# Two residual LayerNorm-ReLU graph convolution layers sharing one adjacency matrix

A Trainium2 kernel in raw Bass, and a series of changes to it. Each change is traced through the code, then its result is given.

Apart from the row-sum matmuls, the kernel splits each matmul operand into an fp32r high part, written by `scalar`, and a residual, written by `vector` or `gpsimd`. `tensor` adds three partial products per block in PSUM. The first phase normalizes 16 row tiles of `x`, transposes them and multiplies by the weight, which sits in `nat[:, 1, :]` until the adjacency needs that buffer. Layer one then loads adjacency rows into the two halves of `nat`, transposes them on `vector` into `tr`, stores them in `adj_t_blocks`, and gathers row and column sums for the degrees. Layer two adds the adjacency to its transpose in units, scales by the inverse root degree, and multiplies by the kept blocks. Every engine runs its own stream, and counting semaphores order them.

## The reference

~~~python
import numpy as np
import jax
import jax.numpy as jnp
def _softmax(x, axis=-1):
    return jax.nn.softmax(x, axis=axis)
def _gelu(x):
    return jax.nn.gelu(x, approximate=True)
def _silu(x):
    return jax.nn.silu(x)
def _sigmoid(x):
    return jax.nn.sigmoid(x)
def _layernorm(x, axis=-1, eps=1e-05):
    m = jnp.mean(x, axis=axis, keepdims=True)
    v = jnp.var(x, axis=axis, keepdims=True)
    return (x - m) / jnp.sqrt(v + eps)
def _scatter_add(tgt, idx, src, axis=0):
    return tgt.at[idx].add(src)
def _segment_sum(src, seg, n):
    return jax.ops.segment_sum(src, seg, n)
kernel_name = 'mk_adj_preln_d2_adj_r2_7664bc'
def setup_inputs(seed: int=0):
    np.random.seed(seed)
    _w = jnp.asarray
    def _rec_inputs():
        import jax
        import jax.numpy as jnp
        _gk = jax.random.key(seed)
        x = 7.22e-05 + 1 * jax.random.normal(jax.random.fold_in(_gk, 1), (2048, 512), jnp.float32)
        _a = jax.random.bernoulli(jax.random.fold_in(_gk, 2), 0.0078125, (2048, 2048))
        _a = jnp.logical_or(_a, jnp.swapaxes(_a, -1, -2))
        _a = jnp.logical_or(_a, jnp.eye(2048, dtype=bool))
        _af = _a.astype(jnp.float32)
        _af = _af * jax.random.uniform(jax.random.fold_in(_gk, 3), (2048, 2048), jnp.float32, 0.05, 1)
        adj = _af
        return (x, adj)
    x, adj = _rec_inputs()
    def _L0_gnn_setup():
        import jax, jax.numpy as jnp
        import numpy as np
        N = 4096
        IN_FEATURES = 512
        OUT_FEATURES = 512
        key = jax.random.key(seed)
        k_x, k_adj, k_w, k_b = jax.random.split(key, 4)
        x = jax.random.normal(k_x, (N, IN_FEATURES), dtype=jnp.float32)
        adj = jax.random.uniform(k_adj, (N, N), dtype=jnp.float32)
        stdv = 1.0 / np.sqrt(OUT_FEATURES)
        weight = jax.random.uniform(k_w, (IN_FEATURES, OUT_FEATURES), dtype=jnp.float32, minval=-stdv, maxval=stdv)
        bias = jax.random.uniform(k_b, (OUT_FEATURES,), dtype=jnp.float32, minval=-stdv, maxval=stdv)
        return {'x': x, 'adj': adj, 'weight': weight, 'bias': bias}
    _L0_gnn_all = _L0_gnn_setup()
    _L0_gnn_in = {k: v for k, v in _L0_gnn_all.items() if k in ('weight', 'bias')}
    del _L0_gnn_all
    def _L1_gnn_setup():
        import jax, jax.numpy as jnp
        import numpy as np
        N = 4096
        D = 512
        def adjacent_mat(adj):
            adj = adj + jnp.eye(adj.shape[0], dtype=adj.dtype)
            deg = jnp.sum(adj, axis=1)
            dinv = jnp.where(deg > 0, deg ** (-0.5), 0.0).astype(adj.dtype)
            return dinv[:, None] * adj * dinv[None, :]
        key = jax.random.key(seed)
        k1, k2 = jax.random.split(key)
        x = jax.random.normal(k1, (N, D), dtype=jnp.float32)
        Coefficient2 = 1e-08 * jnp.ones((N, N), dtype=jnp.float32)
        A = jax.random.uniform(k2, (N, N), dtype=jnp.float32)
        return {'x': x, 'Coefficient2': Coefficient2, 'A': A}
    _L1_gnn_all = _L1_gnn_setup()
    _L1_gnn_in = {k: v for k, v in _L1_gnn_all.items() if k in ()}
    del _L1_gnn_all
    return {'x': x, 'adj': adj, 'L0_gnn_weight': _L0_gnn_in['weight'], 'L0_gnn_bias': _L0_gnn_in['bias']}
def reference(x, adj, L0_gnn_weight, L0_gnn_bias):
    import jax
    import jax.numpy as jnp
    def _L0_gnn_ref(x, adj, weight, bias):
        import jax, jax.numpy as jnp
        import numpy as np
        N = 4096
        IN_FEATURES = 512
        OUT_FEATURES = 512
        support = jnp.matmul(x, weight)
        output = jnp.matmul(adj, support)
        return output + bias
    def _L1_gnn_ref(x, Coefficient2, A):
        import jax, jax.numpy as jnp
        import numpy as np
        N = 4096
        D = 512
        def adjacent_mat(adj):
            adj = adj + jnp.eye(adj.shape[0], dtype=adj.dtype)
            deg = jnp.sum(adj, axis=1)
            dinv = jnp.where(deg > 0, deg ** (-0.5), 0.0).astype(adj.dtype)
            return dinv[:, None] * adj * dinv[None, :]
        A_c = jax.lax.stop_gradient(A)
        adj = adjacent_mat((A_c + A_c.T) * 0.5)
        y = Coefficient2 @ adj
        y = y @ x
        return y
    h = jnp.maximum(_layernorm(x, axis=-1), 0.0)
    x = x + _L0_gnn_ref(h, adj, L0_gnn_weight, L0_gnn_bias)
    h = jnp.maximum(_layernorm(x, axis=-1), 0.0)
    x = x + _L1_gnn_ref(h, adj, adj)
    return x
_drawn_inputs = setup_inputs
def setup_inputs(seed=0):
    import zlib
    import numpy as np
    out = dict(_drawn_inputs(seed))
    spreads = {}
    factors = {'L0_gnn_bias': 8.0}
    for name, (base, spread) in spreads.items():
        noise = np.random.default_rng([zlib.crc32(name.encode()), seed]).standard_normal(out[name].shape)
        drawn = base * np.exp(spread * noise) if base else spread * noise
        out[name] = jnp.asarray(drawn.astype(out[name].dtype))
    for name, factor in factors.items():
        out[name] = (out[name] * factor).astype(out[name].dtype)
    return out
~~~

## The kernel

This version passes the check below.

~~~python
import concourse.bass as bass
from concourse import mybir
from contextlib import ExitStack
def two_layer_graph_conv(nc, x, adj, weight, bias, adj_t_blocks, out):
    fp32 = mybir.dt.float32
    fp32r = mybir.dt.float32r
    ALU = mybir.AluOpType
    ACT = mybir.ActivationFunctionType
    AX = mybir.AxisListType
    P = 128
    B = 32
    G = P // B
    N, D = x.shape
    NT = N // P
    ND = D // P
    W = N // G
    H = NT // 2
    S = 4
    EPS = 1e-5
    SPLIT2, SPLIT3 = NT, NT + 2 * NT
    TILE2, TILE3 = NT, 2 * NT
    x_rows = x.rearrange("(q t a) d -> q a t d", q=G, a=B)
    out_rows = out.rearrange("(q t a) d -> q a t d", q=G, a=B)
    adj_src = adj.rearrange("(c t b) (q j) -> q t b c j", c=G, b=B, q=G)
    adj_half = adj.rearrange("(r k a) (q h m) -> h r k a q m", r=G, a=B, q=G, h=2)
    kept_half = adj_t_blocks.rearrange("(h t) p (k m) -> h k p t m", h=2, m=P)
    ctx = ExitStack()
    with ctx:
        def sb(name, shape, dt=fp32):
            return ctx.enter_context(nc.sbuf_tensor(name, shape, dt))
        def sem(name):
            return ctx.enter_context(nc.semaphore(name))
        act_hi = sb("act_hi", [P, NT, D], fp32r)
        act_lo = sb("act_lo", [P, NT, D], fp32r)
        nxt = sb("nxt", [P, NT, D])
        XS = 3
        x_in = nxt[:, 2:2 + 2 * XS, :]
        res = sb("res", [P, NT, D])
        blk_hi = sb("blk_hi", [P, 2, N], fp32r)
        blk_lo = sb("blk_lo", [P, 2, N], fp32r)
        nat = sb("nat", [P, 2, N])
        tr = sb("tr", [P, 2, N])
        hT_hi = sb("hT_hi", [P, 2, D], fp32r)
        hT_lo = sb("hT_lo", [P, 2, D], fp32r)
        ident = sb("ident", [P, P])
        ident2 = sb("ident2", [P, P])
        same_row = sb("same_row", [P, G, P])
        row_buf = sb("row_buf", [P, D])
        row_part = sb("row_part", [P, NT, G])
        col_part = sb("col_part", [P, 2, NT])
        col_sum = sb("col_sum", [P, NT])
        dinv = sb("dinv", [P, NT])
        half_dinv = sb("half_dinv", [P, NT])
        deg = sb("deg", [P, NT])
        deg_pos = sb("deg_pos", [P, NT])
        deg_c = sb("deg_c", [P, NT])
        deg_t = sb("deg_t", [P, 4, NT])
        stats = sb("stats", [P, 2, 6])
        mv = sb("mv", [P, 2, 2])
        ln_t = sb("ln_t", [P, 4, 2])
        rstd = sb("rstd", [P, 2])
        shift = sb("shift", [P, 2])
        acc = ctx.enter_context(nc.psum_tensor("acc", [P, 8, D], fp32))
        HT, FIRST, SUM = 2, 2, 4
        w_raw, w_hi, w_lo = nat[:, 1, :], blk_hi[:, 1, :], blk_lo[:, 1, :]
        def unit(t, s):
            return t[:, s // 2, (s % 2) * (N // 2):(s % 2 + 1) * (N // 2)]
        s_x_head = [sem("s_x_tile0"), sem("s_x_tile1")]
        s_x = [sem(f"s_x_in{j}") for j in range(XS)]
        s_w = [sem("s_w_loaded0"), sem("s_w_loaded1")]
        s_bias = sem("s_bias_loaded")
        s_ident = sem("s_ident")
        s_same = sem("s_same_row")
        s_whi = sem("s_w_hi")
        s_wlo = sem("s_w_lo")
        s_xb = sem("s_x_plus_bias")
        s_var = sem("s_var_ready")
        s_root = sem("s_root_ready")
        s_norm = sem("s_norm_ready")
        s_h = sem("s_h_ready")
        s_hT = sem("s_hT_psum")
        s_hThi = sem("s_hT_hi")
        s_hTlo = sem("s_hT_lo")
        s_sup = sem("s_support_psum")
        s_ahi = sem("s_act_hi")
        s_alo = sem("s_act_lo")
        s_nat = [sem("s_nat0"), sem("s_nat1")]
        s_natu = [sem(f"s_nat_unit{s}") for s in range(S)]
        s_tru = [sem(f"s_tr_unit{s}") for s in range(S)]
        s_tr = [sem("s_tr0"), sem("s_tr1")]
        s_keep = [sem("s_keep0"), sem("s_keep1")]
        s_trn = sem("s_transposed")
        s_rsum = sem("s_row_part")
        s_cinit = sem("s_col_init")
        s_csum = sem("s_col_sum")
        s_rtot = sem("s_row_sums_psum")
        s_sadd = sem("s_sum_added")
        s_sym = sem("s_sym")
        s_bhi = sem("s_blk_hi")
        s_blo = sem("s_blk_lo")
        s_used = sem("s_act_used")
        s_unit = sem("s_unit_done")
        s_acc = sem("s_acc_done")
        s_x1 = sem("s_x1")
        s_res = sem("s_res")
        s_h1 = sem("s_h1")
        s_z = sem("s_z")
        s_o = sem("s_o")
        s_dvar = sem("s_deg_ready")
        s_droot = sem("s_deg_root")
        s_dinv = sem("s_dinv")
        s_ch = sem("s_dve_chain")
        s_out = sem("s_out")
        block = ctx.enter_context(nc.Block())
        @block.sync
        def _(sp):
            def group(q):
                return slice(B * q, B * (q + 1))
            def load_x(j, slot):
                for q in range(G):
                    sp.dma_start(x_in[group(q), 2 * slot:2 * slot + 2, :], x_rows[q, :, bass.ds(2 * j, 2), :])\
                      .then_inc(s_x[slot], 16)
            def reload_x(j, slot):
                sp.wait_ge(s_h, 2 * (j - XS) + 2)
                sp.wait_ge(s_xb, 2 * (j - XS) + 2)
                load_x(j, slot)
            def load_src(t, par):
                for q in range(G):
                    sp.dma_start(nat[group(q), par, :].rearrange("b (c j) -> b c j", c=G), adj_src[q, t, :, :, :])\
                      .then_inc(s_nat[par], 16)
            for t in range(2):
                for q in range(G):
                    sp.dma_start(x_in[group(q), t, :], x_rows[q, :, t, :]).then_inc(s_x_head[t], 16)
            sp.dma_start(w_raw[:, D:].rearrange("p (c n) -> p c n", n=D),
                         weight[P:, :].rearrange("(c p) n -> p c n", p=P)).then_inc(s_w[1], 16)
            load_x(1, 1)
            load_x(2, 2)
            sp.dma_start(row_buf[:, :], bias.rearrange("(a n) -> a n", a=1).broadcast_to([P, D])).then_inc(s_bias, 16)
            reload_x(3, 0)
            reload_x(4, 1)
            load_src(0, 0)
            reload_x(5, 2)
            reload_x(6, 0)
            reload_x(7, 1)
            sp.wait_ge(s_wlo, ND)
            load_src(1, 1)
            def keep(t, par):
                sp.wait_ge(s_trn, t + 1)
                sp.dma_start(adj_t_blocks[t, :, :], tr[:, par, :]).then_inc(s_keep[par], 16)
            def layer1(t, par):
                keep(t, par)
                sp.wait_ge(s_rsum, t + 1)
                load_src(t + 2, par)
            with sp.Fori(0, NT // 2 - 1) as i:
                layer1(2 * i, 0)
                layer1(2 * i + 1, 1)
            keep(NT - 2, 0)
            keep(NT - 1, 1)
            def load_unit(half, k, s):
                for q in range(G):
                    sp.dma_start(unit(nat, s)[group(q), :].rearrange("a (q m) -> a q m", q=G),
                                 adj_half[half, q, k, :, :, :]).then_inc(s_natu[s], 16)
                sp.dma_start(unit(tr, s).rearrange("p (t m) -> p t m", m=P), kept_half[half, k, :, :, :])\
                  .then_inc(s_tru[s], 16)
            for s in range(S):
                par = s // 2
                sp.wait_ge(s_rsum, NT - 1 + par)
                sp.wait_ge(s_keep[par], 16 * (NT // 2))
                sp.wait_ge(s_keep[1], 16 * (H // 2))
                sp.wait_ge(s_blo, NT - 1 + par)
                load_unit(0, s, s)
            def reload_unit(half, k, s):
                sp.wait_ge(s_sym, NT * half + k - S + 1)
                sp.nop(nofuse=True)
                sp.wait_ge(s_blo, SPLIT2 + NT * half + k - S + 1)
                load_unit(half, k, s)
            with sp.Fori(1, NT // S) as i:
                for s in range(S):
                    reload_unit(0, S * i + s, s)
            with sp.Fori(0, NT // S) as i:
                for s in range(S):
                    reload_unit(1, S * i + s, s)
            def load_kept(v, par):
                sp.dma_start(tr[:, par, :], adj_t_blocks[v, :, :]).then_inc(s_tr[par], 16)
            sp.wait_ge(s_blo, SPLIT3 - 2)
            load_kept(0, 0)
            sp.wait_ge(s_blo, SPLIT3)
            load_kept(1, 1)
            def reload_kept(v, par):
                sp.wait_ge(s_blo, SPLIT3 + v - 1)
                load_kept(v, par)
            def store(v):
                sp.wait_ge(s_o, v + 1)
                for q in range(G):
                    sp.dma_start(out_rows[q, :, v, :], res[group(q), v, :]).then_inc(s_out, 16)
            reload_kept(2, 0)
            with sp.Fori(0, NT // 2 - 2) as i:
                reload_kept(2 * i + 3, 1)
                store(2 * i)
                reload_kept(2 * i + 4, 0)
                store(2 * i + 1)
            reload_kept(NT - 1, 1)
            with sp.Fori(NT - 4, NT) as v:
                store(v)
            sp.wait_ge(s_out, 16 * G * NT)
        @block.gpsimd
        def _(pool):
            nc.gpsimd.memset(ident[:, :], 0.0).then_inc(s_ident, 1)
            nc.gpsimd.memset(ident2[:, :], 0.0).then_inc(s_ident, 1)
            pool.wait_ge(s_ident, 2)
            for m, v in ((ident, 1.0), (ident2, 2.0)):
                nc.gpsimd.affine_select(out=m[:, :], in_=m[:, :], compare_op=ALU.not_equal, fill=v,
                                        base=0, pattern=[[-1, P]], channel_multiplier=1).then_inc(s_ident, 1)
            for c in range(ND):
                n = slice(c * D, (c + 1) * D)
                pool.wait_ge(s_whi, c + 1)
                nc.gpsimd.tensor_tensor(w_lo[:, n], w_raw[:, n], w_hi[:, n].bitcast(fp32), ALU.subtract)\
                  .then_inc(s_wlo, 1)
            def add_bias(t, place, loaded):
                pool.wait_ge(*loaded)
                nc.gpsimd.tensor_tensor(res[:, t, :], x_in[:, place, :], row_buf[:, :], ALU.add).then_inc(s_xb, 1)
            pool.wait_ge(s_bias, 16)
            for t in range(2):
                add_bias(t, t, (s_x_head[t], 16 * G))
            for t in range(2, 4):
                add_bias(t, t, (s_x[1], 16 * G))
            with pool.Fori(0, 2) as i:
                for e in range(2 * XS):
                    slot = (2 + e // 2) % XS
                    add_bias(2 * XS * i + 4 + e, 2 * slot + e % 2, (s_x[slot], 16 * G * (i + (2 if slot == 1 else 1))))
            nc.gpsimd.memset(col_sum[:, :], 0.0).then_inc(s_cinit, 1)
            nc.gpsimd.memset(same_row[:, :, :], 0.0).then_inc(s_same, 1)
            pool.wait_ge(s_same, 1)
            for c in range(G):
                for q in range(G):
                    part = same_row[:, c, B * c:B * (c + 1)]
                    nc.gpsimd.affine_select(out=part, in_=part, compare_op=ALU.not_equal, fill=1.0, base=-B * q,
                                            pattern=[[-1, B]], channel_multiplier=1).then_inc(s_same, 1)
                    pool.wait_ge(s_same, 2 + G * c + q)
            def add_cols(t, par):
                pool.wait_ge(s_bhi, t + 1)
                nc.gpsimd.tensor_tensor(col_sum[:, :], col_sum[:, :], col_part[:, par, :], ALU.add)\
                  .then_inc(s_csum, 1)
                pool.wait_ge(s_csum, t + 1)
            def copy_x1(t):
                pool.wait_ge(s_x1, t + 1)
                nc.gpsimd.tensor_copy(res[:, t, :], row_buf[:, :]).then_inc(s_res, 1)
            pool.wait_ge(s_cinit, 1)
            add_cols(0, 0)
            add_cols(1, 1)
            with pool.Fori(0, NT // 2 - 1) as i:
                copy_x1(2 * i)
                add_cols(2 * i + 2, 0)
                copy_x1(2 * i + 1)
                add_cols(2 * i + 3, 1)
            copy_x1(NT - 2)
            copy_x1(NT - 1)
        @block.tensor
        def _(pe):
            def product(dst, w, a, first, last):
                nc.tensor.matmul(dst, w[0], a[0], start=first, stop=False)
                nc.tensor.matmul(dst, w[0], a[1], start=False, stop=False)
                return nc.tensor.matmul(dst, w[1], a[0], start=False, stop=last)
            def transpose_h(t, par, reused=True):
                pe.wait_ge(s_h, t + 1)
                if reused:
                    pe.wait_ge(s_hTlo, t - 1)
                for c in range(ND):
                    ins = nc.tensor.transpose(acc[:, HT + par, c * P:(c + 1) * P],
                                              nxt[:, par, c * P:(c + 1) * P], ident[:, :])
                ins.then_inc(s_hT, 1)
            def support(t, par, reused=True, first=False):
                pe.wait_ge(s_hThi, t + 1)
                pe.wait_ge(s_hTlo, t + 1)
                if reused:
                    pe.wait_ge(s_alo, t - 1)
                for c in range(ND):
                    k, n = slice(c * P, (c + 1) * P), slice(c * D, (c + 1) * D)
                    if first:
                        pe.wait_ge(s_whi, c + 1)
                        pe.wait_ge(s_wlo, c + 1)
                    ins = product(acc[:, par, :], (hT_hi[:, par, k], hT_lo[:, par, k]),
                                  (w_hi[:, n], w_lo[:, n]), c == 0, c == ND - 1)
                ins.then_inc(s_sup, 1)
            def act_tile(k):
                return act_hi[:, k, :], act_lo[:, k, :]
            def aggregate(split, bank, par, fresh=None, release=False):
                pe.wait_ge(s_bhi, split)
                pe.wait_ge(s_blo, split)
                for k in range(NT):
                    if fresh is not None:
                        pe.wait_ge(s_ahi, fresh + k + 1)
                        pe.wait_ge(s_alo, fresh + k + 1)
                    m = slice(k * P, (k + 1) * P)
                    ins = product(acc[:, bank, :], (blk_hi[:, par, m], blk_lo[:, par, m]), act_tile(k),
                                  k == 0, k == NT - 1)
                    if release and k < NT - 1:
                        ins.then_inc(s_used, 1)
                ins.then_inc(s_acc, 1)
            pe.wait_ge(s_ident, 4)
            transpose_h(0, 0, False)
            transpose_h(1, 1, False)
            support(0, 0, False, first=True)
            transpose_h(2, 0)
            support(1, 1, False)
            with pe.Fori(0, NT // 2 - 2) as i:
                transpose_h(2 * i + 3, 1)
                support(2 * i + 2, 0)
                transpose_h(2 * i + 4, 0)
                support(2 * i + 3, 1)
            transpose_h(NT - 1, 1)
            support(NT - 2, 0)
            support(NT - 1, 1)
            pe.wait_ge(s_alo, NT - 1)
            aggregate(1, 0, 0, fresh=0)
            aggregate(2, 1, 1)
            def layer1(t, par):
                pe.wait_ge(s_x1, t - 1)
                aggregate(t + 1, par, par)
            with pe.Fori(1, NT // 2 - 1) as i:
                layer1(2 * i, 0)
                layer1(2 * i + 1, 1)
            layer1(NT - 2, 0)
            pe.wait_ge(s_same, 1 + G * G)
            pe.wait_ge(s_rsum, NT)
            for c in range(G):
                ins = nc.tensor.matmul(acc[:, SUM, 0:NT], same_row[:, c, :], row_part[:, :, c],
                                       start=c == 0, stop=c == G - 1)
            ins.then_inc(s_rtot, 1)
            pe.wait_ge(s_x1, NT - 2)
            aggregate(NT, 1, 1, release=True)
            def unit_products(half, k, s, bank_free=None, done=None):
                u = NT * half + k
                pe.wait_ge(s_bhi, SPLIT2 + u + 1)
                pe.wait_ge(s_blo, SPLIT2 + u + 1)
                if half == 0:
                    pe.wait_ge(s_ahi, NT + k + 1)
                    pe.wait_ge(s_alo, NT + k + 1)
                for i in range(H):
                    if bank_free is not None:
                        bank_free(i)
                    m = slice(i * P, (i + 1) * P)
                    ins = product(acc[:, (FIRST + i) % 8, :], (unit(blk_hi, s)[:, m], unit(blk_lo, s)[:, m]),
                                  act_tile(k), bank_free is not None, done is not None)
                    if done is not None:
                        ins.then_inc(done, 1)
                if done is None:
                    ins.then_inc(s_unit, 1)
            def free_first(i):
                if (FIRST + i) % 8 == SUM:
                    pe.wait_ge(s_dvar, 1)
                if (FIRST + i) % 8 == 0:
                    pe.wait_ge(s_x1, NT - 1)
                if (FIRST + i) % 8 == 1:
                    pe.wait_ge(s_x1, NT)
            def free_second(i):
                pe.wait_ge(s_z, i + 1)
            for half, bank_free in ((0, free_first), (1, free_second)):
                unit_products(half, 0, 0, bank_free=bank_free)
                with pe.Fori(0, NT // S - 1) as i:
                    for s in range(S):
                        unit_products(half, S * i + s + 1, (s + 1) % S)
                unit_products(half, NT - 3, 1)
                unit_products(half, NT - 2, 2)
                unit_products(half, NT - 1, 3, done=s_acc)
            pe.wait_ge(s_z, H + 1)
            aggregate(SPLIT3 + 1, FIRST, 0, fresh=2 * NT)
            aggregate(SPLIT3 + 2, FIRST + 1, 1)
            with pe.Fori(1, NT // 2) as i:
                pe.wait_ge(s_o, 2 * i - 1)
                aggregate(SPLIT3 + 2 * i + 1, FIRST, 0)
                pe.wait_ge(s_o, 2 * i)
                aggregate(SPLIT3 + 2 * i + 2, FIRST + 1, 1)
        @block.scalar
        def _(act):
            act.dma_start(w_raw[:, 0:D], weight[0:P, :]).then_inc(s_w[0], 16)
            def root(n, c0, c1):
                act.wait_ge(s_var, n + 1)
                nc.scalar.activation(ln_t[:, 1, c0:c1], ln_t[:, 0, c0:c1], ACT.Sqrt).then_inc(s_root, 1)
            def normalize(t, place, n, reused=True):
                par = place % 2
                act.wait_ge(s_norm, n + 1)
                if reused:
                    act.wait_ge(s_hT, t - 1)
                nc.scalar.activation(nxt[:, par, :], x_in[:, place, :], ACT.Relu, scale=rstd[:, par:par + 1],
                                     bias=shift[:, par:par + 1]).then_inc(s_h, 1)
            def split_hT(t, par):
                act.wait_ge(s_hT, t + 1)
                nc.scalar.copy(hT_hi[:, par, :], acc[:, HT + par, :]).then_inc(s_hThi, 1)
            def split_support(t, par):
                act.wait_ge(s_sup, t + 1)
                nc.scalar.copy(act_hi[:, t, :], acc[:, par, :]).then_inc(s_ahi, 1)
            def split_rows(t, par, used=None, blocks=(0, NT)):
                act.wait_ge(s_trn, t + 1)
                if used is not None:
                    act.wait_ge(s_acc, used)
                    act.wait_ge(s_csum, t - 1)
                for k in range(*blocks):
                    m = slice(k * P, (k + 1) * P)
                    ins = nc.scalar.activation(blk_hi[:, par, m], tr[:, par, m], ACT.Copy,
                                               accum_out=col_part[:, par, k:k + 1])
                if blocks[1] == NT:
                    ins.then_inc(s_bhi, 1)
            def normalize1(t):
                act.wait_ge(s_norm, NT // 2 + 1 + t + 1)
                nc.scalar.activation(nxt[:, t, :], row_buf[:, :], ACT.Relu, scale=rstd[:, 0:1],
                                     bias=shift[:, 0:1]).then_inc(s_h1, 1)
            def root1(t):
                root(NT // 2 + 1 + t, 0, 1)
            def split_weight(c):
                act.wait_ge(s_w[min(c, 1)], 16)
                n = slice(c * D, (c + 1) * D)
                nc.scalar.copy(w_hi[:, n], w_raw[:, n]).then_inc(s_whi, 1)
            split_weight(0)
            root(0, 0, 1)
            normalize(0, 0, 0, False)
            split_weight(1)
            root(1, 1, 2)
            split_hT(0, 0)
            normalize(1, 1, 1, False)
            split_weight(2)
            root(2, 0, 2)
            split_weight(3)
            def step(t, e, n=None, roots=True, blocks=None):
                split_hT(t + 1, (e + 1) % 2)
                if n is not None:
                    normalize(t + 2, (e + 2) % (2 * XS), n)
                if roots and e % 2:
                    root(n + 1, 0, 2)
                if blocks is not None:
                    split_rows(0, 0, blocks=blocks)
                split_support(t, e % 2)
            with act.Fori(0, 2) as i:
                for e in range(2 * XS):
                    step(2 * XS * i + e, e, XS * i + 1 + e // 2 + 1)
            step(12, 0, 8, False)
            step(13, 1, 8, False, (0, NT // 2))
            step(14, 2, None, False, (NT // 2, NT))
            split_support(NT - 1, 1)
            act.wait_ge(s_sup, NT)
            split_rows(1, 1)
            split_rows(2, 0, 1)
            root1(0)
            normalize1(0)
            with act.Fori(1, NT // 2 - 1) as i:
                split_rows(2 * i + 1, 1, 2 * i)
                root1(2 * i - 1)
                normalize1(2 * i - 1)
                split_rows(2 * i + 2, 0, 2 * i + 1)
                root1(2 * i)
                normalize1(2 * i)
            split_rows(NT - 1, 1, NT - 2)
            root1(NT - 3)
            normalize1(NT - 3)
            def split_unit(u, s, used):
                act.wait_ge(s_sym, u + 1)
                act.wait_ge(*used)
                nc.scalar.copy(unit(blk_hi, s), unit(tr, s)).then_inc(s_bhi, 1)
            def split_g(k, used=None):
                if used is not None:
                    act.wait_ge(s_used, used)
                act.wait_ge(s_h1, k + 1)
                nc.scalar.activation(act_hi[:, k, :], nxt[:, k, :], ACT.Copy, scale=dinv[:, bass.ds(k, 1)])\
                  .then_inc(s_ahi, 1)
            root1(NT - 2)
            act.wait_ge(s_dvar, 1)
            nc.scalar.activation(deg_t[:, 0, :], deg_c[:, :], ACT.Sqrt).then_inc(s_droot, 1)
            split_unit(0, 0, (s_acc, NT - 1))
            normalize1(NT - 2)
            act.wait_ge(s_dinv, 1)
            split_g(0, 1)
            split_unit(1, 1, (s_acc, NT - 1))
            split_g(1, 2)
            root1(NT - 1)
            split_unit(2, 2, (s_acc, NT))
            normalize1(NT - 1)
            split_g(2)
            split_unit(3, 3, (s_acc, NT))
            split_g(3)
            with act.Fori(1, NT // S) as i:
                for s in range(S):
                    split_unit(S * i + s, s, (s_unit, S * i + s - S + 1))
                    split_g(S * i + s)
            def take_z(u, bank):
                act.wait_ge(s_acc, TILE2 + u + 1)
                nc.scalar.activation(nxt[:, u, :], acc[:, bank % 8, :], ACT.Copy,
                                     scale=half_dinv[:, bass.ds(u, 1)]).then_inc(s_z, 1)
            for s in range(S - 1):
                split_unit(NT + s, s, (s_unit, NT - S + s + 1))
            act.wait_ge(s_alo, 2 * NT)
            for t in range(H):
                take_z(t, FIRST + t)
            split_unit(NT + S - 1, S - 1, (s_acc, NT + H))
            with act.Fori(1, NT // S) as i:
                for s in range(S):
                    split_unit(NT + S * i + s, s, (s_unit, NT + S * i + s - S))
            def split_z(k):
                act.wait_ge(s_z, k + 1)
                nc.scalar.copy(act_hi[:, k, :], nxt[:, k, :]).then_inc(s_ahi, 1)
            def split_kept(v, par, loads, used):
                act.wait_ge(s_tr[par], 16 * loads)
                act.wait_ge(*used)
                nc.scalar.copy(blk_hi[:, par, :], tr[:, par, :]).then_inc(s_bhi, 1)
            with act.Fori(0, H) as k:
                act.wait_ge(s_unit, NT + k)
                split_z(k)
            split_kept(0, 0, 1, (s_unit, 2 * NT - 3))
            for k in range(H, NT):
                take_z(k, FIRST + k - H)
                if k < NT - 1:
                    act.wait_ge(s_unit, NT + k)
                split_z(k)
            split_kept(1, 1, 1, (s_acc, TILE3))
            with act.Fori(1, NT // 2) as i:
                split_kept(2 * i, 0, i + 1, (s_acc, TILE3 + 2 * i - 1))
                split_kept(2 * i + 1, 1, i + 1, (s_acc, TILE3 + 2 * i))
        @block.vector
        def _(dve):
            STATS, NORM = 2, 4
            PAIR = 2 * STATS + NORM
            TILE = STATS + NORM
            HEAD = 2 * (STATS + NORM) - PAIR
            BASE1 = HEAD + (NT // 2) * PAIR
            def chained(ins, n):
                ins.then_inc(s_ch, 1)
                dve.wait_ge(s_ch, n)
            def tile_stats(tile, col, n):
                dve.nop(nofuse=True)
                chained(nc.vector.bn_stats(stats[:, col, :], tile), n + 1)
                dve.nop(nofuse=True)
                chained(nc.vector.bn_aggr(mv[:, col, :], stats[:, col, :]), n + 2)
            def variance(c0, c1):
                nc.vector.tensor_scalar(ln_t[:, 0, c0:c1], mv[:, c0:c1, 1], EPS, None, ALU.add)\
                  .then_inc(s_var, 1)
            def inv_root(out_, v, r, a, b, n):
                chained(nc.vector.reciprocal(r, r), n + 1)
                chained(nc.vector.tensor_tensor(a, r, r, ALU.mult), n + 2)
                chained(nc.vector.scalar_tensor_tensor(b, a, -0.5, v, ALU.mult, ALU.mult), n + 3)
                chained(nc.vector.scalar_tensor_tensor(out_, b, 1.5, r, ALU.add, ALU.mult), n + 4)
            def norm(step, c0, c1, n):
                dve.wait_ge(s_root, step + 1)
                c = slice(c0, c1)
                inv_root(rstd[:, c], ln_t[:, 0, c], ln_t[:, 1, c], ln_t[:, 2, c], ln_t[:, 3, c], n)
                nc.vector.scalar_tensor_tensor(shift[:, c], mv[:, c, 0], -1.0, rstd[:, c],
                                               ALU.mult, ALU.mult).then_inc(s_norm, 1)
            def split_hT(t, par):
                dve.wait_ge(s_hThi, t + 1)
                nc.vector.tensor_tensor(hT_lo[:, par, :], acc[:, HT + par, :], hT_hi[:, par, :].bitcast(fp32),
                                        ALU.subtract).then_inc(s_hTlo, 1)
            def split_support(t, par):
                dve.wait_ge(s_ahi, t + 1)
                nc.vector.tensor_tensor(act_lo[:, t, :], acc[:, par, :], act_hi[:, t, :].bitcast(fp32),
                                        ALU.subtract).then_inc(s_alo, 1)
            def transpose_rows(t, par, j):
                dve.wait_ge(s_nat[par], 16 * G * (j + 1))
                if not isinstance(t, int) or t > 1:
                    dve.wait_ge(s_keep[par], 16 * j)
                    dve.wait_ge(s_blo, t - 1)
                nc.vector.transpose(tr[:, par, :].rearrange("p (k c b) -> p c k b", c=G, b=B),
                                    nat[:, par, :].rearrange("p (c k a) -> p c k a", c=G, a=B))\
                  .then_inc(s_trn, 1)
            def sum_rows(t, par):
                nc.vector.tensor_reduce(row_part[:, t, :], nat[:, par, :].rearrange("p (c j) -> p c j", c=G),
                                        AX.X, ALU.add).then_inc(s_rsum, 1)
            def split_block(n, hi, lo, raw):
                dve.wait_ge(s_bhi, n + 1)
                nc.vector.tensor_tensor(lo, raw, hi.bitcast(fp32), ALU.subtract).then_inc(s_blo, 1)
            def split_tile(n, par):
                split_block(n, blk_hi[:, par, :], blk_lo[:, par, :], tr[:, par, :])
            def take_x1(t, par, n):
                dve.wait_ge(s_acc, t + 1)
                if not isinstance(t, int) or t > 0:
                    dve.wait_ge(s_h1, t)
                    dve.wait_ge(s_res, t)
                nc.vector.tensor_tensor(row_buf[:, :], acc[:, par, :], res[:, t, :], ALU.add).then_inc(s_x1, 1)
                dve.wait_ge(s_x1, t + 1)
                tile_stats(row_buf[:, :], 0, n)
                variance(0, 1)
            def norm1(t, n):
                norm(NT // 2 + 1 + t, 0, 1, n)
            for t in range(2):
                dve.wait_ge(s_x_head[t], 16 * G)
                tile_stats(x_in[:, t, :], t, (STATS + NORM) * t)
                variance(t, t + 1)
                norm(t, t, t + 1, (STATS + NORM) * t + STATS)
            split_hT(0, 0)
            dve.wait_ge(s_x[1], 16 * G)
            dve.wait_ge(s_h, 2)
            tile_stats(x_in[:, 2, :], 0, HEAD + PAIR)
            tile_stats(x_in[:, 3, :], 1, HEAD + PAIR + STATS)
            variance(0, 2)
            norm(2, 0, 2, HEAD + PAIR + 2 * STATS)
            with dve.Fori(0, 2) as i:
                for e in range(2 * XS):
                    t, j = 2 * XS * i + e, XS * i + 2 + e // 2
                    slot = (2 + e // 2) % XS
                    n = HEAD + PAIR * j
                    split_hT(t + 1, (e + 1) % 2)
                    if e % 2 == 0:
                        dve.wait_ge(s_x[slot], 16 * G * (i + (2 if slot == 1 else 1)))
                    tile_stats(x_in[:, 2 * slot + e % 2, :], e % 2, n + STATS * (e % 2))
                    if e % 2:
                        variance(0, 2)
                    split_support(t, e % 2)
                    if e % 2:
                        norm(j + 1, 0, 2, n + 2 * STATS)
            split_hT(NT - 3, 1)
            transpose_rows(0, 0, 0)
            split_support(NT - 4, 0)
            split_hT(NT - 2, 0)
            split_support(NT - 3, 1)
            transpose_rows(1, 1, 0)
            split_hT(NT - 1, 1)
            split_support(NT - 2, 0)
            split_tile(0, 0)
            split_support(NT - 1, 1)
            sum_rows(0, 0)
            dve.wait_ge(s_xb, NT)
            sum_rows(1, 1)
            transpose_rows(2, 0, 1)
            sum_rows(2, 0)
            split_tile(1, 1)
            def layer1(t, par, j, n):
                take_x1(t - 1, 1 - par, n)
                transpose_rows(t + 2, par, j + 1)
                sum_rows(t + 2, par)
                norm1(t - 1, n + STATS)
                split_tile(t + 1, 1 - par)
            layer1(1, 1, 0, BASE1)
            with dve.Fori(1, NT // 2 - 1) as i:
                layer1(2 * i, 0, i, BASE1 + TILE * (2 * i - 1))
                layer1(2 * i + 1, 1, i, BASE1 + TILE * (2 * i))
            n = BASE1 + TILE * (NT - 3)
            take_x1(NT - 3, 1, n)
            norm1(NT - 3, n + STATS)
            split_tile(NT - 1, 1)
            def symmetric(half, s, loads, diag=None):
                dve.wait_ge(s_natu[s], 16 * G * loads)
                dve.wait_ge(s_tru[s], 16 * loads)
                blocks = unit(tr, s).rearrange("p (t q b) -> p t q b", q=G, b=B)
                ins = nc.vector.tensor_tensor(blocks, blocks,
                                              unit(nat, s).rearrange("p (q t b) -> p t q b", q=G, b=B), ALU.add)
                if diag is None:
                    ins.then_inc(s_sym, 1)
                else:
                    ins.then_inc(s_sadd, 1)
                    dve.wait_ge(s_sadd, diag + 1 + H * half)
                    own = unit(tr, s)[:, bass.ds(P * diag, P)]
                    nc.vector.tensor_tensor(own, own, ident2[:, :], ALU.add).then_inc(s_sym, 1)
            def split_unit(u, s):
                split_block(SPLIT2 + u, unit(blk_hi, s), unit(blk_lo, s), unit(tr, s))
            def split_g(k):
                dve.wait_ge(s_ahi, NT + k + 1)
                nc.vector.scalar_tensor_tensor(act_lo[:, k, :], nxt[:, k, :], dinv[:, bass.ds(k, 1)],
                                               act_hi[:, k, :].bitcast(fp32), ALU.mult, ALU.subtract)\
                  .then_inc(s_alo, 1)
            n = BASE1 + TILE * (NT - 2)
            take_x1(NT - 2, 0, n)
            dve.wait_ge(s_csum, NT)
            dve.wait_ge(s_rtot, 1)
            chained(nc.vector.tensor_tensor(deg[:, :], acc[:, SUM, 0:NT], col_sum[:, :], ALU.add), n + STATS + 1)
            chained(nc.vector.tensor_scalar(deg[:, :], deg[:, :], 0.5, 1.0, ALU.mult, ALU.add), n + STATS + 2)
            chained(nc.vector.tensor_scalar(deg_pos[:, :], deg[:, :], 0.0, None, ALU.is_gt), n + STATS + 3)
            nc.vector.tensor_scalar(deg_c[:, :], deg[:, :], 2.0 ** -100, None, ALU.max).then_inc(s_dvar, 1)
            n += STATS + 3
            symmetric(0, 0, 1, 0)
            dve.wait_ge(s_droot, 1)
            inv_root(deg_t[:, 1, :], deg_c[:, :], deg_t[:, 0, :], deg_t[:, 2, :], deg_t[:, 3, :], n)
            chained(nc.vector.tensor_tensor(dinv[:, :], deg_t[:, 1, :], deg_pos[:, :], ALU.mult), n + 5)
            nc.vector.tensor_scalar(half_dinv[:, :], dinv[:, :], 0.5, None, ALU.mult).then_inc(s_dinv, 1)
            norm1(NT - 2, n + 5)
            n += 5 + NORM
            symmetric(0, 1, 1, 1)
            split_unit(0, 0)
            split_g(0)
            split_unit(1, 1)
            split_g(1)
            symmetric(0, 2, 1, 2)
            take_x1(NT - 1, 1, n)
            symmetric(0, 3, 1, 3)
            norm1(NT - 1, n + STATS)
            split_unit(2, 2)
            split_g(2)
            split_unit(3, 3)
            split_g(3)
            def units(half, j, diag):
                u, loads = NT * half + S * j, NT // S * half + j + 1
                own = [S * j + s - (H if half else 0) if diag else None for s in range(S)]
                symmetric(half, 0, loads, own[0])
                for s in range(S):
                    if s < S - 1:
                        symmetric(half, s + 1, loads, own[s + 1])
                    split_unit(u + s, s)
                    if half == 0:
                        split_g(S * j + s)
            units(0, 1, True)
            with dve.Fori(H // S, NT // S) as i:
                units(0, i, False)
            with dve.Fori(0, H // S) as i:
                units(1, i, False)
            with dve.Fori(H // S, NT // S) as i:
                units(1, i, True)
            def split_z(k):
                dve.wait_ge(s_ahi, 2 * NT + k + 1)
                nc.vector.tensor_tensor(act_lo[:, k, :], nxt[:, k, :], act_hi[:, k, :].bitcast(fp32),
                                        ALU.subtract).then_inc(s_alo, 1)
            with dve.Fori(0, H) as k:
                split_z(k)
            split_tile(SPLIT3, 0)
            with dve.Fori(H, NT) as k:
                split_z(k)
            split_tile(SPLIT3 + 1, 1)
            def take_out(v, bank):
                dve.wait_ge(s_acc, TILE3 + v + 1)
                nc.vector.tensor_tensor(res[:, v, :], acc[:, bank, :], res[:, v, :], ALU.add).then_inc(s_o, 1)
            dve.wait_ge(s_res, NT)
            with dve.Fori(1, NT // 2) as i:
                take_out(2 * i - 2, FIRST)
                split_tile(SPLIT3 + 2 * i, 0)
                take_out(2 * i - 1, FIRST + 1)
                split_tile(SPLIT3 + 2 * i + 1, 1)
            take_out(NT - 2, FIRST)
            take_out(NT - 1, FIRST + 1)
_INS = ['x', 'adj', 'L0_gnn_weight', 'L0_gnn_bias']
def kernel(**inputs):
    import numpy as _np
    import concourse.bacc as _bacc
    from concourse import mybir as _mybir
    from concourse.bass_utils import run_bass_kernel_spmd as _run
    nc = _bacc.Bacc("TRN2", target_bir_lowering=False, num_devices=1)
    arrays, args = {}, []
    for name in _INS:
        a = _np.ascontiguousarray(inputs[name])
        arrays[f"in_{name}_dram"] = a
        args.append(nc.dram_tensor(f"in_{name}_dram", a.shape, _mybir.dt.from_np(a.dtype), kind="ExternalInput").ap())
    shape = inputs['x'].shape
    rows = inputs['adj'].shape[0]
    kept = nc.dram_tensor("adj_t_blocks", (rows // 128, 128, rows), _mybir.dt.float32, kind="Internal").ap()
    result = nc.dram_tensor("out_dram", shape, _mybir.dt.float32, kind="ExternalOutput").ap()
    two_layer_graph_conv(nc, *args, kept, result)
    r = _run(nc, [arrays], core_ids=[0])
    return r.results[0]["out_dram"]
~~~

## The check

Each version is built for the chip and then run in the instruction-level simulator with its race detector on. The run must end, and the outputs must be finite and agree with the reference within bounds. A version can fail by a data race (a PSUM bank conflict among them), a semaphore race, a deadlock, NaN or inf, wrong values, a read of memory that it has not written, or a refusal by the build. The simulator fills memory that was never written with NaN and refuses most reads of bytes that still belong to an earlier tile.

## Change 1, to the kernel above

~~~diff
--- before.py
+++ after.py
@@ -96,6 +96,7 @@
         s_rtot = sem("s_row_sums_psum")
         s_sadd = sem("s_sum_added")
         s_sym = sem("s_sym")
+        s_part = sem("s_blk_hi_part")
         s_bhi = sem("s_blk_hi")
         s_blo = sem("s_blk_lo")
         s_used = sem("s_act_used")
@@ -131,6 +132,8 @@
             for t in range(2):
                 for q in range(G):
                     sp.dma_start(x_in[group(q), t, :], x_rows[q, :, t, :]).then_inc(s_x_head[t], 16)
+                if t == 0:
+                    sp.dma_start(w_raw[:, 0:D], weight[0:P, :]).then_inc(s_w[0], 16)
             sp.dma_start(w_raw[:, D:].rearrange("p (c n) -> p c n", n=D),
                          weight[P:, :].rearrange("(c p) n -> p c n", p=P)).then_inc(s_w[1], 16)
             load_x(1, 1)
@@ -373,7 +376,6 @@
                 aggregate(SPLIT3 + 2 * i + 2, FIRST + 1, 1)
         @block.scalar
         def _(act):
-            act.dma_start(w_raw[:, 0:D], weight[0:P, :]).then_inc(s_w[0], 16)
             def root(n, c0, c1):
                 act.wait_ge(s_var, n + 1)
                 nc.scalar.activation(ln_t[:, 1, c0:c1], ln_t[:, 0, c0:c1], ACT.Sqrt).then_inc(s_root, 1)
@@ -390,7 +392,7 @@
             def split_support(t, par):
                 act.wait_ge(s_sup, t + 1)
                 nc.scalar.copy(act_hi[:, t, :], acc[:, par, :]).then_inc(s_ahi, 1)
-            def split_rows(t, par, used=None, blocks=(0, NT)):
+            def split_rows(t, par, used=None, blocks=(0, NT), done=None):
                 act.wait_ge(s_trn, t + 1)
                 if used is not None:
                     act.wait_ge(s_acc, used)
@@ -399,8 +401,7 @@
                     m = slice(k * P, (k + 1) * P)
                     ins = nc.scalar.activation(blk_hi[:, par, m], tr[:, par, m], ACT.Copy,
                                                accum_out=col_part[:, par, k:k + 1])
-                if blocks[1] == NT:
-                    ins.then_inc(s_bhi, 1)
+                ins.then_inc(s_bhi if done is None else done, 1)
             def normalize1(t):
                 act.wait_ge(s_norm, NT // 2 + 1 + t + 1)
                 nc.scalar.activation(nxt[:, t, :], row_buf[:, :], ACT.Relu, scale=rstd[:, 0:1],
@@ -433,9 +434,10 @@
             with act.Fori(0, 2) as i:
                 for e in range(2 * XS):
                     step(2 * XS * i + e, e, XS * i + 1 + e // 2 + 1)
-            step(12, 0, 8, False)
-            step(13, 1, 8, False, (0, NT // 2))
-            step(14, 2, None, False, (NT // 2, NT))
+            C1, C2 = 5, 10
+            step(12, 0, 8, False, (0, C1))
+            step(13, 1, 8, False, (C1, C2))
+            step(14, 2, None, False, (C2, NT))
             split_support(NT - 1, 1)
             act.wait_ge(s_sup, NT)
             split_rows(1, 1)
@@ -582,8 +584,9 @@
                 dve.wait_ge(s_x_head[t], 16 * G)
                 tile_stats(x_in[:, t, :], t, (STATS + NORM) * t)
                 variance(t, t + 1)
+                if t == 1:
+                    split_hT(0, 0)
                 norm(t, t, t + 1, (STATS + NORM) * t + STATS)
-            split_hT(0, 0)
             dve.wait_ge(s_x[1], 16 * G)
             dve.wait_ge(s_h, 2)
             tile_stats(x_in[:, 2, :], 0, HEAD + PAIR)
@@ -601,32 +604,41 @@
                     tile_stats(x_in[:, 2 * slot + e % 2, :], e % 2, n + STATS * (e % 2))
                     if e % 2:
                         variance(0, 2)
-                    split_support(t, e % 2)
                     if e % 2:
                         norm(j + 1, 0, 2, n + 2 * STATS)
+                    split_support(t, e % 2)
+            C2 = 10
             split_hT(NT - 3, 1)
             transpose_rows(0, 0, 0)
             split_support(NT - 4, 0)
             split_hT(NT - 2, 0)
             split_support(NT - 3, 1)
+            split_hT(NT - 1, 1)
+            dve.wait_ge(s_part, 2)
+            m = slice(0, C2 * P)
+            nc.vector.tensor_tensor(blk_lo[:, 0, m], tr[:, 0, m], blk_hi[:, 0, m].bitcast(fp32), ALU.subtract)
+            split_support(NT - 2, 0)
+            m = slice(C2 * P, N)
+            split_block(0, blk_hi[:, 0, m], blk_lo[:, 0, m], tr[:, 0, m])
+            split_support(NT - 1, 1)
             transpose_rows(1, 1, 0)
-            split_hT(NT - 1, 1)
-            split_support(NT - 2, 0)
-            split_tile(0, 0)
-            split_support(NT - 1, 1)
             sum_rows(0, 0)
             dve.wait_ge(s_xb, NT)
             sum_rows(1, 1)
+            split_tile(1, 1)
             transpose_rows(2, 0, 1)
             sum_rows(2, 0)
-            split_tile(1, 1)
             def layer1(t, par, j, n):
                 take_x1(t - 1, 1 - par, n)
                 transpose_rows(t + 2, par, j + 1)
                 sum_rows(t + 2, par)
                 norm1(t - 1, n + STATS)
                 split_tile(t + 1, 1 - par)
-            layer1(1, 1, 0, BASE1)
+            take_x1(0, 0, BASE1)
+            norm1(0, BASE1 + STATS)
+            split_tile(2, 0)
+            transpose_rows(3, 1, 1)
+            sum_rows(3, 1)
             with dve.Fori(1, NT // 2 - 1) as i:
                 layer1(2 * i, 0, i, BASE1 + TILE * (2 * i - 1))
                 layer1(2 * i + 1, 1, i, BASE1 + TILE * (2 * i))
~~~

The change moves the first weight load to the sync queue, makes every `split_rows` call signal on completion, cuts tile 0's split in three, and reorders `vector` work around a new `s_part` wait. Two things are to be checked: whether each `s_bhi` increment stands for one whole finished block, and whether `s_part` receives the two increments that `dve.wait_ge(s_part, 2)` needs.

The last activation of each `split_rows` call now signals `s_bhi if done is None else done`, and `step` calls `split_rows(0, 0, blocks=blocks)` with `done` left at None. The cuts are (0, 5), (5, 10) and (10, 16), so tile 0 alone takes `s_bhi` from 0 to 3. On `gpsimd`, `add_cols(0, 0)` waits for `s_bhi` at 1 and reads all 16 columns of `col_part[:, 0, :]`, while that increment stands for columns 0 to 4. `add_cols(1, 1)` waits for 2, which the second cut supplies, and reads `col_part[:, 1, :]`, whose writer is `split_rows(1, 1)`.

`s_part` gets neither of its two increments, because all three cuts signal `s_bhi`. `vector` stops at `dve.wait_ge(s_part, 2)`, with `transpose_rows(1, 1, 0)` behind it. `s_trn` therefore stays at 1, and `split_rows(1, 1)` needs 2.

That is a deadlock of its own, but `add_cols` does not wait on `s_part`. `gpsimd` passes its `s_bhi` waits first and reads columns of `col_part` that have not been written.

Verdict: it reads memory that it has not written, or goes out of bounds.

Result: the version read memory that it had not written, or went out of bounds.

~~~text
RuntimeError: Attempt to read data for sbuf tensor col_part (id: 21) accessed memory that's partially uninitialized
~~~

## Change 2, to the kernel above

~~~diff
--- before.py
+++ after.py
@@ -96,6 +96,7 @@
         s_rtot = sem("s_row_sums_psum")
         s_sadd = sem("s_sum_added")
         s_sym = sem("s_sym")
+        s_part = sem("s_blk_hi_part")
         s_bhi = sem("s_blk_hi")
         s_blo = sem("s_blk_lo")
         s_used = sem("s_act_used")
@@ -131,6 +132,8 @@
             for t in range(2):
                 for q in range(G):
                     sp.dma_start(x_in[group(q), t, :], x_rows[q, :, t, :]).then_inc(s_x_head[t], 16)
+                if t == 0:
+                    sp.dma_start(w_raw[:, 0:D], weight[0:P, :]).then_inc(s_w[0], 16)
             sp.dma_start(w_raw[:, D:].rearrange("p (c n) -> p c n", n=D),
                          weight[P:, :].rearrange("(c p) n -> p c n", p=P)).then_inc(s_w[1], 16)
             load_x(1, 1)
@@ -373,7 +376,6 @@
                 aggregate(SPLIT3 + 2 * i + 2, FIRST + 1, 1)
         @block.scalar
         def _(act):
-            act.dma_start(w_raw[:, 0:D], weight[0:P, :]).then_inc(s_w[0], 16)
             def root(n, c0, c1):
                 act.wait_ge(s_var, n + 1)
                 nc.scalar.activation(ln_t[:, 1, c0:c1], ln_t[:, 0, c0:c1], ACT.Sqrt).then_inc(s_root, 1)
@@ -390,7 +392,7 @@
             def split_support(t, par):
                 act.wait_ge(s_sup, t + 1)
                 nc.scalar.copy(act_hi[:, t, :], acc[:, par, :]).then_inc(s_ahi, 1)
-            def split_rows(t, par, used=None, blocks=(0, NT)):
+            def split_rows(t, par, used=None, blocks=(0, NT), done=None):
                 act.wait_ge(s_trn, t + 1)
                 if used is not None:
                     act.wait_ge(s_acc, used)
@@ -433,9 +435,10 @@
             with act.Fori(0, 2) as i:
                 for e in range(2 * XS):
                     step(2 * XS * i + e, e, XS * i + 1 + e // 2 + 1)
-            step(12, 0, 8, False)
-            step(13, 1, 8, False, (0, NT // 2))
-            step(14, 2, None, False, (NT // 2, NT))
+            C1, C2 = 5, 10
+            step(12, 0, 8, False, (0, C1))
+            step(13, 1, 8, False, (C1, C2))
+            step(14, 2, None, False, (C2, NT))
             split_support(NT - 1, 1)
             act.wait_ge(s_sup, NT)
             split_rows(1, 1)
@@ -582,8 +585,9 @@
                 dve.wait_ge(s_x_head[t], 16 * G)
                 tile_stats(x_in[:, t, :], t, (STATS + NORM) * t)
                 variance(t, t + 1)
+                if t == 1:
+                    split_hT(0, 0)
                 norm(t, t, t + 1, (STATS + NORM) * t + STATS)
-            split_hT(0, 0)
             dve.wait_ge(s_x[1], 16 * G)
             dve.wait_ge(s_h, 2)
             tile_stats(x_in[:, 2, :], 0, HEAD + PAIR)
@@ -601,9 +605,10 @@
                     tile_stats(x_in[:, 2 * slot + e % 2, :], e % 2, n + STATS * (e % 2))
                     if e % 2:
                         variance(0, 2)
-                    split_support(t, e % 2)
                     if e % 2:
                         norm(j + 1, 0, 2, n + 2 * STATS)
+                    split_support(t, e % 2)
+            C2 = 10
             split_hT(NT - 3, 1)
             transpose_rows(0, 0, 0)
             split_support(NT - 4, 0)
~~~

The change moves the first weight load to the sync queue, cuts tile 0's `split_rows` in three, and on `vector` moves `split_hT(0, 0)` ahead of the second `norm` and `split_support` behind `norm`. Two things are to be checked: whether `norm` rewrites `rstd` and `shift` only after `normalize` has read them, and whether `s_bhi` still rises once for tile 0.

`norm(0, ...)` fills column 0 of `rstd` and `shift`, and `norm(1, ...)` fills column 1. `norm(2, 0, 2, ...)` rewrites both behind `dve.wait_ge(s_h, 2)`, which counts both `normalize` reads. In the loop, `norm(j + 1, 0, 2, ...)` waits for `s_root` at j + 2. `scalar` issues that `root` after the two `normalize` calls that use index j, and the Trainium skill's PSUM page states that ScalarE's queue is strict FIFO. The reads are ordered wherever `split_support` stands. That `root` waits on `s_var`, raised by `variance` ahead of `norm`, and no work queued in front of it needs that step's `split_support`, so no circle forms. The early `split_hT(0, 0)` needs `s_hThi` at 1, whose `scalar` copy depends on `norm(0, ...)` and the second `variance`, both already issued.

The `s_bhi` increment keeps its guard `if blocks[1] == NT`. The cuts end at 5, 10 and 16, so one of three signals, behind all 16 blocks in FIFO order. `add_cols(0, 0)` and `split_tile(0, 0)` at 1 see a whole tile. The first cut's wait for `s_trn` at 1 moves into `step(12, ...)`, behind the `scalar` copy `split_hT(13, 1)` that `vector` needs before `transpose_rows(0, 0, 0)`.

The moved weight load is the one DMA on `s_w[0]`, is issued behind no wait, and supplies the 16 that `split_weight(0)` needs.

Verdict: it passes the check.

Result: the version passed the check.

## Change 3, to the kernel above

~~~diff
--- before.py
+++ after.py
@@ -276,9 +276,6 @@
                     pe.wait_ge(s_alo, t - 1)
                 for c in range(ND):
                     k, n = slice(c * P, (c + 1) * P), slice(c * D, (c + 1) * D)
-                    if first:
-                        pe.wait_ge(s_whi, c + 1)
-                        pe.wait_ge(s_wlo, c + 1)
                     ins = product(acc[:, par, :], (hT_hi[:, par, k], hT_lo[:, par, k]),
                                   (w_hi[:, n], w_lo[:, n]), c == 0, c == ND - 1)
                 ins.then_inc(s_sup, 1)
@@ -300,7 +297,9 @@
             pe.wait_ge(s_ident, 4)
             transpose_h(0, 0, False)
             transpose_h(1, 1, False)
-            support(0, 0, False, first=True)
+            pe.wait_ge(s_whi, 1)
+            pe.wait_ge(s_wlo, 1)
+            support(0, 0, False)
             transpose_h(2, 0)
             support(1, 1, False)
             with pe.Fori(0, NT // 2 - 2) as i:
~~~

The change removes the waits on `s_whi` and `s_wlo` before each weight chunk in `support`, and puts one wait on each, at 1, before `support(0, 0, False)`. Two things are to be checked: whether all `ND` chunks of `w_hi` and `w_lo` are written before the matmuls read them, and whether the new waits can be met where they stand, after `transpose_h(1, 1, False)`.

`support` loops over four chunks and hands `product` the pair `w_hi[:, n]`, `w_lo[:, n]`. `w_lo` is `blk_lo[:, 1, :]`, and `gpsimd` writes it one chunk at a time, raising `s_wlo` once per chunk. `pe.wait_ge(s_wlo, 1)` covers chunk 0, columns 0 to 511.

At c = 1 the first matmul reads `w_hi` columns 512 to 1023. These are ordered: `support` waits for `s_hThi` at 1, and that copy stands behind `split_weight(1)` in the FIFO order of `scalar`. The second matmul reads the same columns of `w_lo`, whose `gpsimd` subtraction raises `s_wlo` to 2. The waits on `s_hThi` and `s_hTlo` concern `scalar` and `vector`, neither of which has waited for that subtraction, so the read of `blk_lo` races with its write. Chunks 2 and 3 are exposed in both `w_hi` and `w_lo`, but chunk 1 of `w_lo` comes first.

The new waits themselves can be met: `split_weight(0)` and the first `gpsimd` subtraction need nothing from `support`. They release `tensor` three residual chunks early.

Verdict: it fails with a data race.

Result: the version failed with a data race.

~~~text
RaceCondition: Single-core race (core 0)
READ(blk_lo) without proper synchronization with prior op WRITE(blk_lo) which is Pool instruction #11, but this READ is only synchronized with Pool instructions through #10.
Prior Instruction I-718 :  PL TensorTensor wait:S[s_w_hi]>=2 out=[dt.float32r@blk_lo_set+2560:[[4096, 128], [1, 512]]] in=[dt.float32@nat_set+2560:[[4096, 128], [1, 512]], dt.float32@blk_hi_set+2560:[[4096, 128], [1, 512]]] op=AluOpType.subtract  update:S[s_w_lo]++1
Current Instruction I-947 :  PE Matmult out=[dt.float32@acc_set:[[4096, 128], [1, 512]]] in=[dt.float32r@blk_lo_set+2560:[[4096, 128], [1, 512]], dt.float32r@hT_hi_set+128:[[1024, 128], [1, 128]]] start_tensor_calc=False stop_tensor_calc=False tile_size=(128, 128) tile_position=(0, 0) 
~~~
